# A change to a kernel

A Trainium2 kernel in raw Bass. Each change is traced through the code before it is run; then its result is given, and at the end why.

## The inputs

From the reference program:

~~~python
kernel_name = 'mk_vit_tower_d1_tok_img4096_r4_1325e6'
~~~

The reference program's inputs, by name, type and shape:

~~~text
x: float32 [16, 128, 64, 2]
L0_tok_log_dt: float32 [128, 2]
L0_tok_Lambda: float32 [64, 2]
L0_attn_weight: float32 [1024, 1024]
L0_attn_mask: int32 [1024, 1024]
L0_ffn_W_base: float32 [1024, 1024]
L0_ffn_b_base: float32 [1024]
L0_ffn_W_router: float32 [8, 1024]
L0_ffn_b_router: float32 [8]
L0_ffn_lora_A: float32 [8, 1024, 16]
L0_ffn_lora_B: float32 [8, 16, 1024]
~~~

## The kernel

This version passes the check below. Parts that the changes do not touch are left out, as marked.

~~~python
import concourse.bass as bass
from concourse import mybir
from contextlib import ExitStack
C, H, N, L = 16, 128, 64, 1024
E, R = 8, 16
P = 128
HT = P // C
TILES = H // HT
KC = L // P
HALF = 512
NA, NB1, NB0 = 8, 8, 16
NM = NA + NB0 + NB1
SA, SB0, SB1 = slice(0, NA), slice(NA, NA + NB0), slice(NA + NB0, NM)
CAT = E * R + E
NWT = L // P
LN_EPS, REC_EPS = 1e-5, 1e-7
K_ID, K_BLK, K_MUL, K_OFF, K_COL = 0, P, 2 * P, 2 * P + NM, 2 * P + 2 * NM
COL_G, COL_H, COL_S, COL_NS, COL_BX, COL_BY, COL_HALF, COL_BQ, COL_EPS = range(9)
K_ALL = K_COL + 9
ROUND = 12582912.0
TWO_PI = 6.28318500518798828125
INV_TWO_PI = 0.15915494309189535
LOG2E, LN2_HI, LN2_LO = 1.4426950408889634, 0.693359375, -2.12194440054690583e-4
DT_STEPS = 14
ROUNDS = (slice(0, 2 * HT), slice(2 * HT, H))
ARG_STEPS, Q_NORM, Q_STEPS = 2, 10, 12
# ... lines 27 to 43 left out
def build_vit_tower(nc, x, log_dt, lam, w_attn, mask, w_base, b_base, w_router, b_router, lora_a, lora_b,
                    consts, out):
    F, FR, I32, BF = mybir.dt.float32, mybir.dt.float32r, mybir.dt.int32, mybir.dt.bfloat16
    ALU, ACT, AX = mybir.AluOpType, mybir.ActivationFunctionType, mybir.AxisListType
    with ExitStack() as ctx:
        def sb(name, shape, dt=F):
            return ctx.enter_context(nc.sbuf_tensor(name, shape, dt))
        def sb_twice(raw_name, raw_shape, raw_dt, name, shape):
            with nc.sbuf_tensor(raw_name, raw_shape, raw_dt) as raw:
                pass
            return raw, sb(name, shape, FR)
        def ps(name, shape):
            return ctx.enter_context(nc.psum_tensor(name, shape, F))
        def sem(name):
            return ctx.enter_context(nc.semaphore(name))
# ... lines 59 to 66 left out
        bias_r = sb("bias_r", [P, E])
# ... lines 68 to 95 left out
        st1, st2 = sb("st1", [P, 8]), sb("st2", [P, 2, 8])
# ... lines 97 to 100 left out
        mask_sum = sb("mask_sum", [P, NWT, L // 32])
        acc_a = ps("acc_a", [P, L])
        acc_b = ps("acc_b", [P, L])
        turnp = ps("turnp", [P, L])
        small = ps("small", [P, HALF])
        xps = ps("xps", [P, HALF])
        consts_in, ldt_in, lam_in, bias_in, lora_in, lorb_in, rt_in, x_in = (sem(n) for n in (
            "consts_in", "ldt_in", "lam_in", "bias_in", "lora_in", "lorb_in", "rt_in", "x_in"))
        wa_in = [sem(f"wa_in{j}") for j in range(NWT)]
        wb_in = [sem(f"wb_in{j}") for j in range(NWT)]
        mask_in = [sem(f"mask_in{j}") for j in range(NWT)]
        out_stored = [sem("out_stored0"), sem("out_stored1")]
        dt_step, dt_t, turn_step, arg_step, arg_a, arg_f = (sem(n) for n in (
            "dt_step", "dt_t", "turn_step", "arg_step", "arg_a", "arg_f"))
# ... lines 115 to 131 left out
        h2t_ready, h2t_hi, h2t_lo, cat_ready, gate_chain, hw_ready = (sem(n) for n in (
            "h2t_ready", "h2t_hi", "h2t_lo", "cat_ready", "gate_chain", "hw_ready"))
# ... lines 134 to 137 left out
        def col(i):
            return kst[:, K_COL + i:K_COL + i + 1]
# ... lines 140 to 145 left out
        cat_raw = wr_raw[:, :, 1, :]
        slot = [b[:, 2 * H * i:2 * H * (i + 1)].rearrange("p (s h) -> p s h", s=2)
                for b in (lb_raw, bias) for i in range(4)]
        def block_bank(j):
            bank = acc_a[:, HALF:L] if j % 2 else acc_a[:, 0:HALF] if j < NWT // 2 else small
            return bank[:, 0:L // 32]
        BY_POOL = (6,)
        CENTRE_LAST = 2
        HK = KC // 2
        def raw_half(i):
            return wa_raw[:, i // 2, (i % 2) * HALF:(i % 2 + 1) * HALF]
        def half_bank(i):
            return acc_b[:, (i % 2) * HALF:(i % 2 + 1) * HALF]
# ... lines 159 to 166 left out
        LOOP = range(2, TILES - 4)
        def steps(eng, step):
            with eng.Fori(0, len(LOOP) // 2) as i:
                for u in range(2):
                    step(i * 2 + (LOOP.start + u), (LOOP.start + u) % 2)
            for t in range(LOOP.stop, TILES):
                step(t, t % 2)
# ... lines 174 to 180 left out
        def real(t):
            return not isinstance(t, int) or 0 <= t < TILES
# ... lines 183 to 188 left out
        def x1_of(t):
            return (x2_hi, x2_lo) if at(t, 0) else (x1_hi, x1_lo)
        block = ctx.enter_context(nc.Block())
        @block.sync
        def _(sp):
            def load_x(t):
                if later(t, 1):
                    sp.wait_ge(x_twice, t)
                sp.dma_start(xn[:, :, :].rearrange("p n r -> p (n r)"), x_v[t]).then_inc(x_in, 16)
            sp.dma_start(ldt[:, :], log_dt).then_inc(ldt_in, 16)
            for j in range(NWT):
                sp.dma_start(mask_rows[j], mask[j * P:(j + 1) * P, :]).then_inc(mask_in[j], 16)
                sp.dma_start(wa_rows[j], w_attn[j * P:(j + 1) * P, :]).then_inc(wa_in[j], 16)
            load_x(1)
            for j in range(NWT):
                sp.dma_start(wb_rows[j], w_base[j * P:(j + 1) * P, :]).then_inc(wb_in[j], 16)
            for k in range(KC):
                sp.dma_start(cat_raw[:, k, 0:E * R].rearrange("p (e r) -> p e r", e=E), lora_v[k]).then_inc(lora_in, 16)
            load_x(2)
            sp.dma_start(bias_r[:, :], b_router.partition_broadcast(P)).then_inc(bias_in, 16)
            sp.wait_ge(q_ready, len(ROUNDS))
            sp.dma_start(lb_raw[:, :], lora_b.rearrange("e r l -> (e r) l")).then_inc(lorb_in, 16)
            sp.dma_start(bias[:, :], b_base.partition_broadcast(P)).then_inc(bias_in, 16)
            load_x(3)
            load_x(4)
            def store(t, par, cols=slice(0, L)):
                sp.dma_start(out_v[t][:, :, cols], h2[par][:, cols]).then_inc(out_stored[par], 16)
            sp.wait_ge(out_ready, 1)
            store(0, 0)
            def step(t, par):
                if real(t + 3):
                    load_x(t + 3)
                sp.wait_ge(out_ready, t)
                store(t - 1, 1 - par)
            steps(sp, step)
            for n in range(2):
                sp.wait_ge(out_ready, TILES + n)
                store(TILES - 1, 1, slice(n * HALF, (n + 1) * HALF))
            sp.wait_ge(out_stored[0], 8 * TILES)
            sp.wait_ge(out_stored[1], 8 * TILES + 16)
        @block.tensor
        def _(pe):
            def block_sums(j):
                pe.wait_ge(mask_summed, j + 1)
                if j >= 2:
                    pe.wait_ge(wa_masked, j - 1)
                pe.matmul(block_bank(j), kst[:, K_BLK:K_BLK + P], mask_sum[:, j, :],
                          start=True, stop=True).then_inc(blk_ready, 1)
            def dt_transposes():
                pe.wait_ge(consts_in, 16)
                pe.wait_ge(dt_step, DT_STEPS)
                for r in range(2):
                    mm = pe.transpose(small[:, r * P:(r + 1) * P], dt_p[:, r:r + 1].to_broadcast([P, P]), ident)
                mm.then_inc(dt_t, 1)
            def wa_transposes(j):
                if j < CENTRE_LAST:
                    pe.wait_ge(wa_centred, j + 1)
                else:
                    pe.wait_ge(wa_centred_last, j + 1 - CENTRE_LAST)
                for i in (2 * j, 2 * j + 1):
                    if i >= 2:
                        pe.wait_ge(wa_high, i - 1)
                        if (i - 2) // 2 in BY_POOL:
                            pe.wait_ge(wa_copied, raws(i - 1))
                        else:
                            pe.wait_ge(wa_low_direct, i - 1 - raws(i - 1))
                    for k in range(HK):
                        c = (i % 2 * HK + k) * P
                        mm = pe.transpose(half_bank(i)[:, k * P:(k + 1) * P], wa_rows[j][:, c:c + P], ident)
                    mm.then_inc(wa_t, 1)
            def wa_rows_ready(n):
                pe.wait_ge(wa_high, 2 * n)
                pe.wait_ge(wa_low, raws(2 * n) // 2)
                pe.wait_ge(wa_low_direct, 2 * n - raws(2 * n))
            def wb_half(i):
                j = i // 2
                if i >= 2:
                    pe.wait_ge(wb_high, i - 1)
                    pe.wait_ge(wb_low, i - 1)
                else:
                    pe.wait_ge(wa_high, 2 * NWT)
                    pe.wait_ge(wa_copied, raws(2 * NWT))
                    pe.wait_ge(wa_low_direct, 2 * NWT - raws(2 * NWT))
                pe.wait_ge(wb_in[j], 16)
                for k in range(HK):
                    c = (i % 2 * HK + k) * P
                    mm = pe.transpose(half_bank(i)[:, k * P:(k + 1) * P], wb_rows[j][:, c:c + P], ident)
                mm.then_inc(wb_t, 1)
            def x_transposes(t):
                pe.wait_ge(x_twice, t + 1)
                if later(t, 1):
                    pe.wait_ge(v_ready, t)
                for r in range(2):
                    mm = pe.transpose(xps[:, r * P:(r + 1) * P], xd[:, r, :, :].rearrange("p d n -> p (d n)"), ident)
                mm.then_inc(w_ready, 1)
            def k_transposed(t):
                pe.wait_ge(v_ready, t + 1)
                pe.wait_ge(b_ready, t + 1)
                for h in range(HT):
                    mm = pe.matmul(turnp[:, h * P:(h + 1) * P], b_sb[:, h, :, :].rearrange("p x y -> p (x y)"),
                                   v_sb[:, h, :, :].rearrange("p a c -> p (a c)"), start=True, stop=True)
                mm.then_inc(kt_ready, 1)
            def k_rows(t):
                pe.wait_ge(kt_hi, t + 1)
                pe.wait_ge(kt_copied, t + 1)
                for k in range(KC):
                    mm = pe.transpose(turnp[:, k * P:(k + 1) * P], kt_full[:, k, :], ident)
                mm.then_inc(h1_ready, 1)
            def h2_transposes(t, par):
                pe.wait_ge(h2_centred, t + 1)
                for k in range(KC):
                    mm = pe.transpose(turnp[:, k * P:(k + 1) * P], h2[par][:, k * P:(k + 1) * P], ident)
                mm.then_inc(h2t_ready, 1)
# ... lines 302 to 306 left out
            def product(acc, hi, lo, w_hi, w_lo, k, first, last, halves=(0, 1)):
# ... lines 308 to 310 left out
                return mm
            def first_attention(n, chunks, beside=None):
                for k in chunks:
                    mm = product(acc_a, x2_hi[:, k, :], x2_lo[:, k, :], wa_hi, wa_lo, k, k == 0, k == KC - 1, (n,))
                    if n == 1 and k == KC - 1:
                        mm.then_inc(attn_ready, 1)
                    if beside is not None and k in beside:
                        wb_half(beside[k])
            def lora_router(t):
                x_hi, x_lo = x2_of(t)
                for k in range(KC):
                    pe.matmul(small[:, 0:2 * CAT], x_hi[:, k, :], wr[:, k, :, :].rearrange("p s n -> p (s n)"),
                              start=k == 0, stop=False)
                    mm = pe.matmul(small[:, 0:CAT], x_lo[:, k, :], wr[:, k, 0, :], start=False, stop=k == KC - 1)
                mm.then_inc(cat_ready, 1)
            def gated_transpose(t):
                pe.wait_ge(hw_ready, t + 1)
                pe.transpose(small[:, 0:P], hw_sb[:, :, :].rearrange("p e r -> p (e r)"), ident).then_inc(hwt_ready, 1)
            def base(t, k, halves=(0, 1)):
                x_hi, x_lo = x2_of(t)
                product(acc_b, x_hi[:, k, :], x_lo[:, k, :], wb_hi, wb_lo, k, k == 0, False, halves)
            def experts(halves=(0, 1)):
                product(acc_b, hw_hi[:, :], hw_lo[:, :], lb_hi, lb_lo, None, False, True, halves).then_inc(ffn_ready, 1)
            def attention(t, k):
                mm = product(acc_a, x1_hi[:, k, :], x1_lo[:, k, :], wa_hi, wa_lo, k, k == 0, k == KC - 1)
                if k == KC - 1:
                    mm.then_inc(attn_ready, 1)
# ... lines 338 to 355 left out
                        h2_transposes(t, par)
                    if k == KC - 2:
                        gated_transpose(t - 1)
                    base(t - 1, k)
                pe.wait_ge(hwt_lo, t)
                experts()
            dt_transposes()
            x_transposes(0)
            block_sums(0)
            block_sums(1)
            block_sums(2)
            wa_transposes(0)
            k_transposed(0)
            wa_transposes(1)
            block_sums(3)
            wa_transposes(2)
            k_rows(0)
            block_sums(4)
            wa_transposes(3)
            block_sums(5)
            x_transposes(1)
            block_sums(6)
            wa_transposes(4)
            pe.wait_ge(kt_lo, 1)
            wa_rows_ready(NWT // 2)
            first_attention(0, range(0, 3))
            block_sums(7)
            wa_transposes(5)
            first_attention(0, range(3, 6))
            wa_transposes(6)
            first_attention(0, range(6, KC))
            wa_transposes(7)
            pe.wait_ge(rt_in, 16)
            pe.transpose(small[:, HALF - rt_rows:HALF], rt_stage, ident[0:rt_rows, 0:rt_rows]).then_inc(rt_t, 1)
            pe.wait_ge(h1_copied, 1)
            k_transposed(1)
            x_transposes(2)
            wa_rows_ready(NWT)
            first_attention(1, range(KC), {1: 0, 2: 1, 4: 2, 6: 3})
            k_rows(1)
            wb_half(4)
            wb_half(5)
            pe.wait_ge(h2_ready, 1)
            pe.wait_ge(kt_lo, 2)
            half = {0: 6, 1: 7, 2: 8, 3: 9, 4: 10, 5: 11, 6: 12, 7: 13}
            for k in range(KC):
                attention(1, k)
                if k == KC // 2:
                    pe.wait_ge(h1_copied, 2)
                    h2_transposes(0, 0)
                wb_half(half[k])
            wb_half(14)
            wb_half(15)
            pe.wait_ge(h2t_lo, 1)
            k_transposed(2)
            pe.wait_ge(cat_lo, 1)
            lora_router(0)
            pe.wait_ge(wb_high, 2 * NWT)
            pe.wait_ge(wb_low, 2 * NWT)
            for k in range(KC):
                if k == 2:
                    x_transposes(3)
                if k == KC // 2:
                    k_rows(2)
                if k == KC - 2:
                    gated_transpose(0)
                base(0, k)
            pe.wait_ge(lorb_lo, 1)
            pe.wait_ge(hwt_lo, 1)
            experts()
            steps(pe, step)
            pe.wait_ge(h2t_lo, TILES)
            pe.wait_ge(hwt_lo, TILES - 1)
            lora_router(TILES - 1)
# ... lines 430 to 441 left out
        def _(act):
            def q_tanh(r):
                hs = ROUNDS[r]
                act.wait_ge(arg_a, r + 1)
                act.activation(slot[5][:, :, hs], slot[1][:, :, hs], ACT.Tanh, scale=0.5).then_inc(tanh_done, 1)
            def q_sines(r):
                hs = ROUNDS[r]
                act.wait_ge(arg_f, r + 1)
                act.activation(slot[6][:, :, hs], slot[2][:, :, hs], ACT.Sin, scale=TWO_PI)
                act.activation(slot[7][:, :, hs], slot[2][:, :, hs], ACT.Sin, scale=TWO_PI / 2).then_inc(half_sines, 1)
            def wa_centre(j):
                act.wait_ge(wa_masked, j + 1)
                act.activation(wa_neg[:, j:j + 1], wa_sum[:, j:j + 1], ACT.Copy, scale=-1.0 / L).then_inc(wa_mean, 1)
                act.wait_ge(wa_mean, j + 1)
                act.activation(wa_rows[j], wa_rows[j], ACT.Identity, bias=wa_neg[:, j:j + 1]).then_inc(wa_centred, 1)
            def wa_copies(j):
                for i in (2 * j, 2 * j + 1):
                    act.wait_ge(wa_t, i + 1)
                    act.activation(half_of(wa_hi, i), half_bank(i), ACT.Copy).then_inc(wa_high, 1)
                    if j in BY_POOL:
                        act.activation(raw_half(i), half_bank(i), ACT.Copy).then_inc(wa_copied, 1)
            def wb_highs(i):
                act.wait_ge(wb_t, i + 1)
                if i == 0:
                    act.wait_ge(mask_summed, NWT)
                act.activation(half_of(wb_hi, i), half_bank(i), ACT.Copy).then_inc(wb_high, 1)
            def x_rows_twice(t):
                act.wait_ge(x_in, t * 16 + 16)
                if later(t, 1):
                    act.wait_ge(w_ready, t)
                for r in range(2):
                    op = act.activation(xd[:, r, :, :], xn[:, :, r].unsqueeze(1).to_broadcast([P, 2, N]), ACT.Copy)
                op.then_inc(x_twice, 1)
            def exponentials(t):
                act.wait_ge(tab_exponent, t + 1)
                if later(t, 1):
                    act.wait_ge(b_ready, t)
                act.activation(er_t[:, :, :], er_t[:, :, :], ACT.Exp).then_inc(tab_exp, 1)
            def sines(t):
                act.wait_ge(tab_phase, t + 1)
                g_a, g_b0 = g_t[:, :, 0:NA], g_t[:, :, NA:NA + NB0]
                h_a, h_b0 = h_t[:, :, 0:NA], h_t[:, :, NA:NA + NB0]
                act.activation(xy[:, 0], g_a, ACT.Sin, scale=-TWO_PI, bias=col(COL_BX))
                act.activation(xy[:, 1], h_a, ACT.Sin, scale=col(COL_S), bias=col(COL_BY))
                act.activation(pp[:, 0], a_t[:, :, :], ACT.Sin, scale=-TWO_PI, bias=col(COL_HALF))
                act.activation(pp[:, 1], u_t[:, :, SB1], ACT.Sin, scale=col(COL_S))
                act.activation(qq[:, 0], g_b0, ACT.Sin, scale=col(COL_S), bias=col(COL_BX))
                act.activation(qq[:, 1], h_b0, ACT.Sin, scale=col(COL_NS), bias=col(COL_BQ))\
                    .then_inc(tab_sin, 1)
            def exp_and_sin(t):
                exponentials(t)
                sines(t)
            def k_high(t):
                by_head = turnp[:, :].rearrange("p (h a c) -> p h a c", h=HT, a=NA)
                act.wait_ge(kt_ready, t + 1)
                act.activation(kt_full.rearrange("p a (h c) -> p h a c", c=C), by_head, ACT.Copy).then_inc(kt_copied, 1)
                if later(t, 2):
                    act.wait_ge(attn_ready, t)
                act.activation(x1_of(t)[0][:, :, :].rearrange("p a (h c) -> p h a c", c=C), by_head, ACT.Copy)\
                    .then_inc(kt_hi, 1)
            def h2_deviation(t, par):
                s = st2[:, par, :]
                act.wait_ge(h2_ready, t + 1)
                act.activation(s[:, 1:2], s[:, 0:1], ACT.Copy, scale=-1.0 / L).then_inc(h2_mean, 1)
                act.wait_ge(h2_mean, t + 1)
                act.activation(h2[par][:, :], h2[par][:, :], ACT.Identity, bias=s[:, 1:2]).then_inc(h2_centred, 1)
                act.wait_ge(h2_centred, t + 1)
                act.activation(junk[:, :], h2[par][:, :], ACT.Square, accum_out=s[:, 2:3]).then_inc(h2_square, 1)
                act.wait_ge(h2_square, t + 1)
                act.activation(s[:, 3:4], s[:, 2:3], ACT.Sqrt, scale=1.0 / L, bias=col(COL_EPS)).then_inc(h2_dev, 1)
            def k_copy(t):
                act.wait_ge(h1_ready, t + 1)
                if later(t, 1):
                    act.wait_ge(h2_ready, t)
                act.activation(h1[:, :], turnp[:, :], ACT.Copy, accum_out=st1[:, 0:1]).then_inc(h1_copied, 1)
            def k_deviation(t):
                act.wait_ge(h1_copied, t + 1)
                act.activation(st1[:, 1:2], st1[:, 0:1], ACT.Copy, scale=-1.0 / L).then_inc(h1_stat, 1)
                act.wait_ge(h1_stat, t * 2 + 1)
                act.activation(junk[:, :], h1[:, :], ACT.Square, bias=st1[:, 1:2], accum_out=st1[:, 2:3]).then_inc(h1_stat, 1)
                act.wait_ge(h1_stat, t * 2 + 2)
                act.activation(st1[:, 3:4], st1[:, 2:3], ACT.Sqrt, scale=1.0 / L, bias=col(COL_EPS)).then_inc(h1_dev, 1)
            def h2_high(t):
                act.wait_ge(h2t_ready, t + 1)
                act.activation(x2_of(t)[0][:, :, :].rearrange("p k n -> p (k n)"), turnp[:, :], ACT.Copy)\
                    .then_inc(h2t_hi, 1)
            def gated_high(t):
                act.wait_ge(hwt_ready, t + 1)
                act.activation(hw_hi[:, :], small[:, 0:P], ACT.Copy).then_inc(hwt_hi, 1)
            def step(t, par):
                act.wait_ge(ffn_ready, t - 1)
                h2_high(t - 1)
                if real(t + 2):
                    x_rows_twice(t + 2)
                    exp_and_sin(t + 2)
                if real(t + 1):
                    k_high(t + 1)
                h2_deviation(t, par)
                if real(t + 1):
                    k_copy(t + 1)
                    k_deviation(t + 1)
                gated_high(t - 1)
            act.dma_start(kst[:, :], consts).then_inc(consts_in, 16)
            act.dma_start(lam_sb[0:N, :], lam).then_inc(lam_in, 16)
            act.dma_start(lam_sb[N:P, :], lam).then_inc(lam_in, 16)
            act.dma_start(xn[:, :, :].rearrange("p n r -> p (n r)"), x_v[0]).then_inc(x_in, 16)
            act.dma_start(rt_stage, w_router.rearrange("e (k p) -> (e k) p", p=P)).then_inc(rt_in, 16)
            act.wait_ge(consts_in, 16)
            act.activation(junk[:, 0:1], col(COL_EPS), ACT.Exp)
            x_rows_twice(0)
            q_tanh(0)
            exponentials(0)
            q_sines(0)
            sines(0)
            wa_centre(0)
            wa_copies(0)
            wa_centre(1)
            k_high(0)
            wa_copies(1)
            wa_copies(2)
            k_copy(0)
            wa_copies(3)
            x_rows_twice(1)
            q_tanh(1)
            exponentials(1)
            q_sines(1)
            sines(1)
            wa_copies(4)
            wa_copies(5)
            k_deviation(0)
            wa_copies(6)
            wa_copies(7)
            x_rows_twice(2)
            wb_highs(0)
            wb_highs(1)
            k_high(1)
            wb_highs(2)
            wb_highs(3)
            exponentials(2)
            sines(2)
            wb_highs(4)
            wb_highs(5)
            k_copy(1)
            h2_deviation(0, 0)
            wb_highs(6)
            k_deviation(1)
            for i in range(7, 11):
                wb_highs(i)
            h2_high(0)
            for i in range(11, 16):
                wb_highs(i)
            act.wait_ge(lora_in, 16 * KC)
            act.wait_ge(rt_copied, 1)
            act.activation(wr[:, :, 0, :], cat_raw, ACT.Copy).then_inc(cat_hi, 1)
            k_high(2)
            h2_deviation(1, 1)
            act.wait_ge(lorb_in, 16)
            act.activation(lb_hi[:, :], lb_raw[:, :], ACT.Copy).then_inc(lorb_hi, 1)
            x_rows_twice(3)
            exp_and_sin(3)
            k_copy(2)
            k_deviation(2)
            gated_high(0)
            steps(act, step)
            act.wait_ge(attn_ready, TILES)
            h2_high(TILES - 1)
            gated_high(TILES - 1)
        @block.gpsimd
        def _(pool):
            def parameters(r):
# ... lines 612 to 657 left out
                pool.tensor_tensor(qi[:, hs], b0, m1, ALU.mult).then_inc(q_ready, 1)
            def table_b(t):
                pool.wait_ge(b_chain, t * 3 + 1)
                if t > 0:
                    pool.wait_ge(h1_ready, t)
                    pool.wait_ge(kt_lo, t)
                pool.tensor_tensor(whole(b_sb), *b_factors(0), ALU.mult).then_inc(b_chain, 1)
                pool.tensor_tensor(b_terms(h2[1]), *b_factors(1), ALU.mult).then_inc(b_chain, 1)
                pool.wait_ge(b_chain, t * 3 + 3)
                pool.tensor_tensor(whole(b_sb), whole(b_sb), b_terms(h2[1]), ALU.add).then_inc(b_ready, 1)
            def wa_centre(j):
                pool.wait_ge(wa_masked, j + 1)
                pool.tensor_scalar(wa_neg[:, j:j + 1], wa_sum[:, j:j + 1], -1.0 / L, 0.0, ALU.mult, ALU.add)\
                    .then_inc(wa_mean_last, 1)
                pool.wait_ge(wa_mean_last, j + 1 - CENTRE_LAST)
                pool.tensor_scalar(wa_rows[j], wa_rows[j], 1.0, wa_neg[:, j:j + 1], ALU.mult, ALU.add)\
                    .then_inc(wa_centred_last, 1)
            def wa_lows(j):
                pool.wait_ge(wa_copied, raws(2 * j + 2))
                pool.tensor_tensor(wa_lo[:, j], wa_rows[j].rearrange("p (k n) -> p k n", n=P), wa_hi[:, j].bitcast(F),
                                   ALU.subtract).then_inc(wa_low, 1)
            parameters(0)
            table_b(0)
            wa_centre(2)
            wa_centre(3)
            wa_centre(4)
            wa_centre(5)
            wa_centre(6)
            wa_centre(7)
            table_b(1)
            wa_lows(6)
            parameters(1)
            table_b(2)
            pool.wait_ge(cat_hi, 1)
            pool.tensor_tensor(wr[:, :, 1, :], cat_raw, wr[:, :, 0, :].bitcast(F), ALU.subtract).then_inc(cat_lo, 1)
            pool.wait_ge(lorb_hi, 1)
            pool.tensor_tensor(lb_lo[:, :], lb_raw[:, :], lb_hi[:, :].bitcast(F), ALU.subtract).then_inc(lorb_lo, 1)
            def add_bias(t, par):
                pool.wait_ge(h2t_ready, t + 1)
                pool.wait_ge(h2_dev, t + 1)
                pool.tensor_tensor(h2[par][:, :], h2[par][:, :], st2[:, par, 1:2].to_broadcast([P, L]), ALU.subtract)\
                    .then_inc(mean_added, 1)
                pool.wait_ge(mean_added, t + 1)
                pool.tensor_tensor(h2[par][:, :], h2[par][:, :], bias[:, :], ALU.add).then_inc(bias_added, 1)
            def step(t, par):
                add_bias(t - 1, 1 - par)
            pool.wait_ge(bias_in, 32)
            add_bias(0, 0)
            steps(pool, step)
            add_bias(TILES - 1, 1)
        @block.vector
        def _(dve):
            def chained(s, base):
# ... lines 711 to 716 left out
            def dt_exponential():
                link = chained(dt_step, 0)
                x_, k_, r_, p_, w_ = (b[:, :] for b in (ldt, dt_k, dt_r, dt_p, dt_w))
                dve.wait_ge(ldt_in, 16)
                link(dve.tensor_scalar(k_, x_, LOG2E, ROUND, ALU.mult, ALU.add))
                link(dve.tensor_scalar(k_, k_, ROUND, None, ALU.subtract))
# ... lines 723 to 730 left out
            def signs():
                dve.wait_ge(lam_in, 32)
                dve.tensor_scalar(gt[:, :], lam_sb[:, 0:1], 0.0, None, ALU.is_gt).then_inc(turn_step, 1)
                dve.wait_ge(turn_step, 1)
                dve.tensor_scalar(neg_gt[:, :], gt[:, :], -1.0, None, ALU.mult)
                dve.tensor_scalar(flip[:, :], gt[:, :], -2.0, 1.0, ALU.mult, ALU.add).then_inc(turn_step, 1)
                dve.wait_ge(consts_in, 16)
                dve.wait_ge(turn_step, 2)
                dve.scalar_tensor_tensor(mul[:, :], kst[:, K_OFF:K_OFF + NM], neg_gt[:, 0:1], kst[:, K_MUL:K_MUL + NM],
                                         ALU.mult, ALU.add)
            def dec_and_turn():
# ... lines 742 to 746 left out
                dve.wait_ge(turn_step, 4)
            def q_arguments(r):
                link = chained(arg_step, r * ARG_STEPS)
                hs = ROUNDS[r]
                a_, f_, k_ = slot[1], slot[2], slot[3]
                dve.tensor_scalar(a_[:, 0, hs], dec[:, hs], flip[:, 0:1], None, ALU.mult)
                dve.tensor_scalar(a_[:, 1, hs], dec[:, hs], flip[:, 0:1], float(L), ALU.mult, ALU.mult).then_inc(arg_a, 1)
                dve.tensor_scalar(f_[:, 0, hs], turn[:, hs], flip[:, 0:1], None, ALU.mult)
                link(dve.tensor_scalar(f_[:, 1, hs], turn[:, hs], flip[:, 0:1], float(L), ALU.mult, ALU.mult))
                link(dve.tensor_scalar(k_[:, :, hs], f_[:, :, hs], ROUND, -ROUND, ALU.add, ALU.add))
                dve.tensor_tensor(f_[:, :, hs], f_[:, :, hs], k_[:, :, hs], ALU.subtract).then_inc(arg_f, 1)
            def reciprocal_of_tanh(r):
                hs = ROUNDS[r]
                dve.wait_ge(tanh_done, r + 1)
                dve.wait_ge(arg_f, r + 1)
                dve.tensor_scalar(slot[3][:, :, hs], slot[5][:, :, hs], -0.5, 0.5, ALU.mult, ALU.add).then_inc(tanh_step, 1)
                dve.wait_ge(tanh_step, r + 1)
                dve.reciprocal(slot[3][:, :, hs], slot[3][:, :, hs]).then_inc(tanh_reciprocal, 1)
            def reciprocal_of_norm(r):
                dve.wait_ge(qstep, r * Q_STEPS + Q_NORM)
                dve.reciprocal(slot[1][:, 1, ROUNDS[r]], slot[1][:, 0, ROUNDS[r]]).then_inc(norm_reciprocal, 1)
            def mask_sums(j):
                dve.wait_ge(mask_in[j], 16)
                dve.tensor_reduce(mask_sum[:, j, :], mask_rows[j].rearrange("p (k b) -> p k b", b=32), AX.X, ALU.add)\
                    .then_inc(mask_summed, 1)
            def wa_mask(j):
                dve.wait_ge(blk_ready, j + 1)
                dve.wait_ge(wa_in[j], 16)
                blocks = block_bank(j).unsqueeze(2).to_broadcast([P, L // 32, 32])
                rows = wa_rows[j].rearrange("p (k b) -> p k b", b=32)
                dve.scalar_tensor_tensor(rows, blocks, 0.0, rows, ALU.is_gt, ALU.mult, accum_out=wa_sum[:, j:j + 1])\
                    .then_inc(wa_masked, 1)
            def wa_lows(j):
                for i in (2 * j, 2 * j + 1):
                    dve.wait_ge(wa_high, i + 1)
                    dve.tensor_tensor(half_of(wa_lo, i), half_bank(i), half_of(wa_hi, i).bitcast(F), ALU.subtract)\
                        .then_inc(wa_low_direct, 1)
            def wb_lows(i):
                dve.wait_ge(wb_high, i + 1)
                dve.wait_ge(wb_t, i + 1)
                dve.tensor_tensor(half_of(wb_lo, i), half_bank(i), half_of(wb_hi, i).bitcast(F), ALU.subtract)\
                    .then_inc(wb_low, 1)
# ... lines 789 to 792 left out
            def phases(t):
                link = chained(tab_chain, t * 3)
                heads = bass.ds(t * HT, HT)
                m = mul[:, :].unsqueeze(1).to_broadcast([P, HT, NM])
                dve.tensor_tensor(er_t[:, :, :], over_j(dec[:, heads], NM), m, ALU.mult).then_inc(tab_exponent, 1)
                link(dve.tensor_tensor(u_t[:, :, :], over_j(turn[:, heads], NM), m, ALU.mult))
                link(dve.tensor_scalar(k_t, u_t[:, :, :], ROUND, -ROUND, ALU.add, ALU.add))
                link(dve.tensor_tensor(u_t[:, :, :], u_t[:, :, :], k_t, ALU.subtract))
                ab = u_t[:, :, 0:NA + NB0]
                dve.scalar_tensor_tensor(g_t, ab, col(COL_G), ab, ALU.mult, ALU.max)
                dve.scalar_tensor_tensor(h_t, ab, col(COL_H), ab, ALU.mult, ALU.max)
                dve.scalar_tensor_tensor(a_t[:, :, :], u_t[:, :, SB1], -1.0, u_t[:, :, SB1], ALU.mult, ALU.max)\
                    .then_inc(tab_phase, 1)
            def table_v(t):
                heads = bass.ds(t * HT, HT)
                def q(v):
                    return v[:, heads].unsqueeze(1).unsqueeze(3).to_broadcast([P, 2, HT, NA])
                def w(r):
                    rows = xps[:, r * P:(r + 1) * P].rearrange("p (h c) -> p h c", c=C)
                    return rows.unsqueeze(2).to_broadcast([P, HT, NA, C])
                def u(i):
                    return u12[:, i].unsqueeze(3).to_broadcast([P, HT, NA, C])
                tmp4 = tmp[:, :].rearrange("p (h a c) -> p h a c", h=HT, a=NA)
                dve.wait_ge(tab_sin, t + 1)
                if not later(t, 3):
                    dve.wait_ge(q_ready, 1 if t < 2 else 2)
                dve.tensor_tensor(whole(xy), whole(xy), decay(SA, NA), ALU.mult).then_inc(v_chain, 1)
                dve.wait_ge(v_chain, t * 4 + 1)
                dve.tensor_tensor(whole(t1), whole(xy), q(qr), ALU.mult)
                dve.tensor_tensor(whole(t2), whole(xy), q(qi), ALU.mult).then_inc(v_chain, 1)
                dve.wait_ge(v_chain, t * 4 + 2)
                dve.tensor_tensor(u12[:, 0], t1[:, 0], t2[:, 1], ALU.add)
                dve.tensor_tensor(u12[:, 1], t1[:, 1], t2[:, 0], ALU.subtract).then_inc(v_chain, 1)
                dve.wait_ge(w_ready, t + 1)
                if later(t, 1):
                    dve.wait_ge(kt_ready, t)
                    dve.wait_ge(b_ready, t)
                dve.wait_ge(v_chain, t * 4 + 3)
                dve.tensor_tensor(whole(v_sb), w(0), u(0), ALU.mult)
                dve.tensor_tensor(tmp4, w(1), u(1), ALU.mult).then_inc(v_chain, 1)
                dve.wait_ge(v_chain, t * 4 + 4)
                dve.tensor_tensor(whole(v_sb), whole(v_sb), tmp4, ALU.add).then_inc(v_ready, 1)
            def decay_b(t):
                dve.wait_ge(tab_sin, t + 1)
                dve.tensor_tensor(whole(pp), whole(pp), decay(SB1, NB1), ALU.mult)
                dve.tensor_tensor(whole(qq), whole(qq), decay(SB0, NB0), ALU.mult).then_inc(b_chain, 1)
            def table_b(t):
                decay_b(t)
                dve.wait_ge(h1_ready, t)
                dve.wait_ge(kt_lo, t)
                dve.wait_ge(v_ready, t + 1)
                dve.wait_ge(b_chain, t * 3 + 1)
                dve.tensor_tensor(whole(b_sb), *b_factors(0), ALU.mult)
                dve.tensor_tensor(b_terms(tmp), *b_factors(1), ALU.mult).then_inc(b_chain, 2)
                dve.wait_ge(b_chain, t * 3 + 3)
                dve.tensor_tensor(whole(b_sb), whole(b_sb), b_terms(tmp), ALU.add).then_inc(b_ready, 1)
            def k_low(t):
                dve.wait_ge(kt_copied, t + 1)
                dve.wait_ge(kt_hi, t + 1)
                hi, lo = x1_of(t)
                if at(t, 2):
                    dve.wait_ge(attn_ready, t)
                dve.tensor_tensor(lo[:, :, :], kt_full, hi[:, :, :].bitcast(F), ALU.subtract).then_inc(kt_lo, 1)
# ... lines 856 to 865 left out
            def attention_residual(t, par):
                dve.wait_ge(attn_ready, t + 1)
                dve.wait_ge(rs1_chain, t * 4 + 4)
                dve.scalar_tensor_tensor(h2[par][:, :], acc_a[:, :], st1[:, 4:5], h1[:, :], ALU.mult, ALU.add,
                                         accum_out=st2[:, par, 0:1]).then_inc(h2_ready, 1)
            def gates(t, par):
                link = chained(gate_chain, t * 9)
                z, cnt, tot, inv, cand, w = (gs[:, i, :] for i in range(6))
                z_j = z.unsqueeze(1).to_broadcast([P, E, E])
                z_i = z.unsqueeze(2).to_broadcast([P, E, E])
                dve.wait_ge(cat_ready, t + 1)
                dve.wait_ge(rs2_chain, t * 4 + 4)
                link(dve.tensor_copy(cat[:, :], small[:, CAT:2 * CAT]))
                link(dve.tensor_tensor(cat[:, :], small[:, 0:CAT], cat[:, :], ALU.add))
                link(dve.scalar_tensor_tensor(z, cat[:, E * R:CAT], st2[:, par, 4:5], bias_r[:, :], ALU.mult, ALU.add))
                link(dve.tensor_tensor(gate[:, 0], z_j, z_i, ALU.is_ge))
                dve.tensor_reduce(cnt, gate[:, 0], AX.X, ALU.add)
                link(dve.tensor_tensor(gate[:, 1], gate[:, 0], z_j, ALU.mult))
                dve.reciprocal(inv, cnt)
                link(dve.tensor_reduce(tot, gate[:, 1], AX.X, ALU.add))
                link(dve.scalar_tensor_tensor(cand, tot, -1.0, inv, ALU.add, ALU.mult))
                link(dve.tensor_reduce(tau[:, :], cand, AX.X, ALU.max))
                link(dve.tensor_scalar(w, z, tau[:, 0:1], 0.0, ALU.subtract, ALU.max))
                dve.tensor_tensor(hw_sb[:, :, :], cat[:, 0:E * R].rearrange("p (e r) -> p e r", e=E),
                                  w.unsqueeze(2).to_broadcast([P, E, R]), ALU.mult).then_inc(hw_ready, 1)
            def h2_low(t):
                dve.wait_ge(h2t_hi, t + 1)
                hi, lo = x2_of(t)
                dve.tensor_tensor(lo[:, :, :].rearrange("p k n -> p (k n)"), turnp[:, :],
                                  hi[:, :, :].bitcast(F).rearrange("p k n -> p (k n)"), ALU.subtract)\
                    .then_inc(h2t_lo, 1)
            def gated_low(t):
                dve.wait_ge(hwt_hi, t + 1)
                dve.tensor_tensor(hw_lo[:, :], small[:, 0:P], hw_hi[:, :].bitcast(F), ALU.subtract).then_inc(hwt_lo, 1)
            def result(t, par, cols=slice(0, L)):
                dve.wait_ge(bias_added, t + 1)
                h = h2[par][:, cols]
                dve.scalar_tensor_tensor(h, acc_b[:, cols], st2[:, par, 4:5], h, ALU.mult, ALU.add).then_inc(out_ready, 1)
            def h1_reciprocal(t):
                reciprocal_deviation(st1, h1_dev, rs1_chain, t)
            def h2_reciprocal(t, par):
                reciprocal_deviation(st2[:, par, :], h2_dev, rs2_chain, t)
            def step(t, par):
# ... lines 909 to 923 left out
                if at(t, TILES - 1):
                    h2_low(t)
                dve.wait_ge(ffn_ready, t)
                result(t - 1, 1 - par)
            dt_exponential()
            signs()
            dec_and_turn()
            q_arguments(0)
            phases(0)
            reciprocal_of_tanh(0)
            mask_sums(0)
            mask_sums(1)
            wa_mask(0)
            mask_sums(2)
            decay_b(0)
            wa_mask(1)
            reciprocal_of_norm(0)
            table_v(0)
            wa_lows(0)
            mask_sums(3)
            wa_mask(2)
            mask_sums(4)
            wa_mask(3)
            q_arguments(1)
            k_low(0)
            wa_lows(1)
            phases(1)
            wa_lows(2)
            mask_sums(5)
            wa_mask(4)
            mask_sums(6)
            wa_lows(3)
            wa_mask(5)
            reciprocal_of_tanh(1)
            mask_sums(7)
            wa_mask(6)
            wa_lows(4)
            wa_mask(7)
            wa_lows(5)
            decay_b(1)
            table_v(1)
            wa_lows(7)
            h1_reciprocal(0)
            dve.wait_ge(rt_t, 1)
            dve.tensor_copy(cat_raw[:, :, E * R:CAT],
                            small[:, HALF - rt_rows:HALF].rearrange("p (e k) -> p k e", e=E)).then_inc(rt_copied, 1)
            wb_lows(0)
            wb_lows(1)
            k_low(1)
            phases(2)
            wb_lows(2)
            wb_lows(3)
            attention_residual(0, 0)
            wb_lows(4)
            wb_lows(5)
            decay_b(2)
            h1_reciprocal(1)
            reciprocal_of_norm(1)
            for i in range(6, 10):
                wb_lows(i)
            table_v(2)
            wb_lows(10)
            h2_low(0)
            for i in range(11, 2 * NWT):
                wb_lows(i)
            dve.wait_ge(b_ready, 3)
            attention_residual(1, 1)
            phases(3)
            dve.wait_ge(bias_in, 32)
            h2_reciprocal(0, 0)
            k_low(2)
            gates(0, 0)
            table_v(3)
            gated_low(0)
            dve.wait_ge(ffn_ready, 1)
            result(0, 0)
            steps(dve, step)
            h2_reciprocal(TILES - 1, 1)
            gates(TILES - 1, 1)
            gated_low(TILES - 1)
# ... lines 1004 to 1006 left out
_INS = ['x', 'L0_tok_log_dt', 'L0_tok_Lambda', 'L0_attn_weight', 'L0_attn_mask', 'L0_ffn_W_base', 'L0_ffn_b_base',
        'L0_ffn_W_router', 'L0_ffn_b_router', 'L0_ffn_lora_A', 'L0_ffn_lora_B']
def kernel(**inputs):
# ... lines 1010 to 1018 left out
    for name, a in arrays.items():
        args.append(nc.dram_tensor(name, a.shape, _mybir.dt.from_np(a.dtype), kind="ExternalInput").ap())
    out = nc.dram_tensor("out", (C, H, L), _mybir.dt.float32, kind="ExternalOutput").ap()
# ... lines 1022 to 1024 left out
~~~

## The check

Each version is built for the chip and then run in the instruction-level simulator with its race detector on. The run must end, and the outputs must be finite and agree with the reference within bounds. A version can fail by a data race, a semaphore race, a deadlock, NaN or inf, wrong values, a read of memory that it has not written, or a refusal by the build. The simulator fills memory that was never written with NaN and refuses most reads of bytes that still belong to an earlier tile.

## Change 1, to the kernel above

~~~diff
--- before.py
+++ after.py
@@ -149,7 +149,7 @@
         def block_bank(j):
             bank = acc_a[:, HALF:L] if j % 2 else acc_a[:, 0:HALF] if j < NWT // 2 else small
             return bank[:, 0:L // 32]
-        BY_POOL = (6,)
+        BY_POOL = (1, 3, 4, 6)
         CENTRE_LAST = 2
         HK = KC // 2
         def raw_half(i):
@@ -359,67 +359,69 @@
                     base(t - 1, k)
                 pe.wait_ge(hwt_lo, t)
                 experts()
+            block_sums(0)
             dt_transposes()
             x_transposes(0)
-            block_sums(0)
+            wa_transposes(0)
             block_sums(1)
             block_sums(2)
-            wa_transposes(0)
+            block_sums(3)
+            wa_transposes(1)
+            block_sums(4)
+            wa_transposes(2)
+            block_sums(5)
+            wa_transposes(3)
+            wa_transposes(4)
             k_transposed(0)
-            wa_transposes(1)
-            block_sums(3)
-            wa_transposes(2)
+            block_sums(6)
+            x_transposes(1)
             k_rows(0)
-            block_sums(4)
-            wa_transposes(3)
-            block_sums(5)
-            x_transposes(1)
-            block_sums(6)
-            wa_transposes(4)
+            wa_transposes(5)
+            block_sums(7)
             pe.wait_ge(kt_lo, 1)
             wa_rows_ready(NWT // 2)
             first_attention(0, range(0, 3))
-            block_sums(7)
-            wa_transposes(5)
+            wa_transposes(6)
             first_attention(0, range(3, 6))
-            wa_transposes(6)
+            wa_transposes(7)
             first_attention(0, range(6, KC))
-            wa_transposes(7)
             pe.wait_ge(rt_in, 16)
             pe.transpose(small[:, HALF - rt_rows:HALF], rt_stage, ident[0:rt_rows, 0:rt_rows]).then_inc(rt_t, 1)
+            wb_half(0)
             pe.wait_ge(h1_copied, 1)
             k_transposed(1)
+            wb_half(1)
+            wa_rows_ready(NWT)
+            first_attention(1, range(KC), {1: 2, 3: 3, 4: 4, 5: 5, 6: 6, 7: 7})
             x_transposes(2)
-            wa_rows_ready(NWT)
-            first_attention(1, range(KC), {1: 0, 2: 1, 4: 2, 6: 3})
+            wb_half(8)
             k_rows(1)
-            wb_half(4)
-            wb_half(5)
             pe.wait_ge(h2_ready, 1)
             pe.wait_ge(kt_lo, 2)
-            half = {0: 6, 1: 7, 2: 8, 3: 9, 4: 10, 5: 11, 6: 12, 7: 13}
+            half = {1: 9, 3: 10, 4: 11, 5: 12, 6: 13}
             for k in range(KC):
                 attention(1, k)
                 if k == KC // 2:
                     pe.wait_ge(h1_copied, 2)
                     h2_transposes(0, 0)
-                wb_half(half[k])
+                if k in half:
+                    wb_half(half[k])
             wb_half(14)
             wb_half(15)
             pe.wait_ge(h2t_lo, 1)
-            k_transposed(2)
             pe.wait_ge(cat_lo, 1)
             lora_router(0)
             pe.wait_ge(wb_high, 2 * NWT)
             pe.wait_ge(wb_low, 2 * NWT)
             for k in range(KC):
                 if k == 2:
+                    k_transposed(2)
+                if k == KC // 2:
                     x_transposes(3)
-                if k == KC // 2:
-                    k_rows(2)
                 if k == KC - 2:
                     gated_transpose(0)
                 base(0, k)
+            k_rows(2)
             pe.wait_ge(lorb_lo, 1)
             pe.wait_ge(hwt_lo, 1)
             experts()
@@ -499,12 +501,14 @@
                     act.wait_ge(attn_ready, t)
                 act.activation(x1_of(t)[0][:, :, :].rearrange("p a (h c) -> p h a c", c=C), by_head, ACT.Copy)\
                     .then_inc(kt_hi, 1)
-            def h2_deviation(t, par):
+            def h2_centre(t, par):
                 s = st2[:, par, :]
                 act.wait_ge(h2_ready, t + 1)
                 act.activation(s[:, 1:2], s[:, 0:1], ACT.Copy, scale=-1.0 / L).then_inc(h2_mean, 1)
                 act.wait_ge(h2_mean, t + 1)
                 act.activation(h2[par][:, :], h2[par][:, :], ACT.Identity, bias=s[:, 1:2]).then_inc(h2_centred, 1)
+            def h2_deviation(t, par):
+                s = st2[:, par, :]
                 act.wait_ge(h2_centred, t + 1)
                 act.activation(junk[:, :], h2[par][:, :], ACT.Square, accum_out=s[:, 2:3]).then_inc(h2_square, 1)
                 act.wait_ge(h2_square, t + 1)
@@ -536,6 +540,7 @@
                     exp_and_sin(t + 2)
                 if real(t + 1):
                     k_high(t + 1)
+                h2_centre(t, par)
                 h2_deviation(t, par)
                 if real(t + 1):
                     k_copy(t + 1)
@@ -549,59 +554,64 @@
             act.wait_ge(consts_in, 16)
             act.activation(junk[:, 0:1], col(COL_EPS), ACT.Exp)
             x_rows_twice(0)
+            wa_centre(0)
+            wa_copies(0)
             q_tanh(0)
             exponentials(0)
             q_sines(0)
             sines(0)
-            wa_centre(0)
-            wa_copies(0)
             wa_centre(1)
-            k_high(0)
             wa_copies(1)
             wa_copies(2)
-            k_copy(0)
+            x_rows_twice(1)
             wa_copies(3)
-            x_rows_twice(1)
+            wa_copies(4)
             q_tanh(1)
+            k_high(0)
             exponentials(1)
             q_sines(1)
             sines(1)
-            wa_copies(4)
+            k_copy(0)
             wa_copies(5)
-            k_deviation(0)
             wa_copies(6)
             wa_copies(7)
+            k_deviation(0)
+            wb_highs(0)
             x_rows_twice(2)
-            wb_highs(0)
             wb_highs(1)
             k_high(1)
             wb_highs(2)
             wb_highs(3)
+            wb_highs(4)
             exponentials(2)
+            for i in range(5, 9):
+                wb_highs(i)
             sines(2)
-            wb_highs(4)
-            wb_highs(5)
+            wb_highs(9)
+            h2_centre(0, 0)
             k_copy(1)
-            h2_deviation(0, 0)
-            wb_highs(6)
-            k_deviation(1)
-            for i in range(7, 11):
-                wb_highs(i)
-            h2_high(0)
-            for i in range(11, 16):
-                wb_highs(i)
             act.wait_ge(lora_in, 16 * KC)
             act.wait_ge(rt_copied, 1)
             act.activation(wr[:, :, 0, :], cat_raw, ACT.Copy).then_inc(cat_hi, 1)
-            k_high(2)
-            h2_deviation(1, 1)
+            wb_highs(10)
+            wb_highs(11)
+            k_deviation(1)
+            h2_high(0)
+            wb_highs(12)
+            wb_highs(13)
+            h2_deviation(0, 0)
+            wb_highs(14)
+            wb_highs(15)
             act.wait_ge(lorb_in, 16)
             act.activation(lb_hi[:, :], lb_raw[:, :], ACT.Copy).then_inc(lorb_hi, 1)
+            k_high(2)
+            h2_centre(1, 1)
+            gated_high(0)
+            k_copy(2)
+            k_deviation(2)
+            h2_deviation(1, 1)
             x_rows_twice(3)
             exp_and_sin(3)
-            k_copy(2)
-            k_deviation(2)
-            gated_high(0)
             steps(act, step)
             act.wait_ge(attn_ready, TILES)
             h2_high(TILES - 1)
@@ -677,19 +687,22 @@
                 pool.tensor_tensor(wa_lo[:, j], wa_rows[j].rearrange("p (k n) -> p k n", n=P), wa_hi[:, j].bitcast(F),
                                    ALU.subtract).then_inc(wa_low, 1)
             parameters(0)
-            table_b(0)
             wa_centre(2)
             wa_centre(3)
             wa_centre(4)
+            table_b(0)
+            wa_lows(1)
+            wa_lows(3)
             wa_centre(5)
+            wa_lows(4)
             wa_centre(6)
             wa_centre(7)
             table_b(1)
             wa_lows(6)
             parameters(1)
-            table_b(2)
             pool.wait_ge(cat_hi, 1)
             pool.tensor_tensor(wr[:, :, 1, :], cat_raw, wr[:, :, 0, :].bitcast(F), ALU.subtract).then_inc(cat_lo, 1)
+            table_b(2)
             pool.wait_ge(lorb_hi, 1)
             pool.tensor_tensor(lb_lo[:, :], lb_raw[:, :], lb_hi[:, :].bitcast(F), ALU.subtract).then_inc(lorb_lo, 1)
             def add_bias(t, par):
@@ -927,74 +940,74 @@
                 result(t - 1, 1 - par)
             dt_exponential()
             signs()
+            mask_sums(0)
             dec_and_turn()
+            wa_mask(0)
+            mask_sums(1)
             q_arguments(0)
             phases(0)
             reciprocal_of_tanh(0)
-            mask_sums(0)
-            mask_sums(1)
-            wa_mask(0)
             mask_sums(2)
-            decay_b(0)
             wa_mask(1)
-            reciprocal_of_norm(0)
-            table_v(0)
+            mask_sums(3)
             wa_lows(0)
-            mask_sums(3)
             wa_mask(2)
             mask_sums(4)
             wa_mask(3)
-            q_arguments(1)
-            k_low(0)
-            wa_lows(1)
-            phases(1)
-            wa_lows(2)
+            reciprocal_of_norm(0)
             mask_sums(5)
             wa_mask(4)
+            decay_b(0)
+            wa_lows(2)
+            table_v(0)
             mask_sums(6)
-            wa_lows(3)
+            q_arguments(1)
             wa_mask(5)
-            reciprocal_of_tanh(1)
+            phases(1)
             mask_sums(7)
             wa_mask(6)
-            wa_lows(4)
+            k_low(0)
             wa_mask(7)
             wa_lows(5)
             decay_b(1)
             table_v(1)
             wa_lows(7)
+            reciprocal_of_tanh(1)
+            wb_lows(0)
+            phases(2)
+            wb_lows(1)
+            wb_lows(2)
             h1_reciprocal(0)
+            wb_lows(3)
+            wb_lows(4)
             dve.wait_ge(rt_t, 1)
             dve.tensor_copy(cat_raw[:, :, E * R:CAT],
                             small[:, HALF - rt_rows:HALF].rearrange("p (e k) -> p k e", e=E)).then_inc(rt_copied, 1)
-            wb_lows(0)
-            wb_lows(1)
             k_low(1)
-            phases(2)
-            wb_lows(2)
-            wb_lows(3)
+            wb_lows(5)
+            wb_lows(6)
             attention_residual(0, 0)
-            wb_lows(4)
-            wb_lows(5)
-            decay_b(2)
-            h1_reciprocal(1)
+            wb_lows(7)
+            wb_lows(8)
             reciprocal_of_norm(1)
-            for i in range(6, 10):
-                wb_lows(i)
+            wb_lows(9)
             table_v(2)
             wb_lows(10)
+            wb_lows(11)
+            decay_b(2)
             h2_low(0)
-            for i in range(11, 2 * NWT):
+            for i in range(12, 2 * NWT):
                 wb_lows(i)
+            h2_reciprocal(0, 0)
+            h1_reciprocal(1)
+            gates(0, 0)
+            k_low(2)
+            gated_low(0)
             dve.wait_ge(b_ready, 3)
             attention_residual(1, 1)
             phases(3)
+            table_v(3)
             dve.wait_ge(bias_in, 32)
-            h2_reciprocal(0, 0)
-            k_low(2)
-            gates(0, 0)
-            table_v(3)
-            gated_low(0)
             dve.wait_ge(ffn_ready, 1)
             result(0, 0)
             steps(dve, step)
~~~

### Trace

1. Hunks in order.
- `BY_POOL` becomes (1, 3, 4, 6). It touches `raws`, `wa_copied`, `wa_low`, `wa_low_direct`, and `raw_half` slots 1, 3, 4, 6.
- PE start-up is reordered: `block_sums(0)` goes first, the `wa_transposes`, `wb_half` and `first_attention` interleave changes, and `k_transposed(2)`, `x_transposes(3)` and `k_rows(2)` move inside or behind `base(0, k)`. Banks: `acc_a`, `acc_b`, `small`, `turnp`, `xps`.
- ACT: `h2_deviation` is split into `h2_centre` and the rest, the loop `step` calls both, and the prologue is reordered.
- Pool: `wa_lows(1)`, `wa_lows(3)` and `wa_lows(4)` are added, `table_b(0)` comes later, and `cat_lo` comes before `table_b(2)`.
- DVE: the prologue is reordered, `wa_lows(1)`, `wa_lows(3)` and `wa_lows(4)` are removed, and the `bias_in` wait now follows `gates(0, 0)`.

2. Does `block_sums(0)` read `kst` before it lands? PE's own `wait_ge(consts_in, 16)` sits in `dt_transposes`, now later. `block_sums(0)` waits `mask_summed >= 1`. DVE issues `mask_sums(0)` after `signs()`, which contains `dve.wait_ge(consts_in, 16)`. The order therefore passes through DVE, and the read is covered.

3. `BY_POOL` counts, taking `raws(n)` as the halves below n that belong to Pool (its body is left out).
- `wa_transposes(1)`: i=2 and 3 wait direct 1 and 2, from `wa_lows(0)`.
- `wa_transposes(2)`: `wa_copied` 1 and 2.
- `wa_transposes(3)`: direct 5-2=3 and 4, from DVE `wa_lows(2)`.
- `wa_transposes(4)`: copied 3 and 4. `wa_transposes(5)`: copied 5 and 6.
- `wa_transposes(6)`: direct 11-6=5 and 6, from `wa_lows(5)`.
- `wa_transposes(7)`: copied 7 and 8.
- `wa_rows_ready(4)`: high 8, low 2 (Pool 1 and 3), direct 4. `wa_rows_ready(8)`: low 4, direct 8.

All totals agree with the calls present.

4. Could ACT's raw copy overwrite rows PE still reads? `raw_half(2j)` covers columns 0 to 511 after `wa_t` for that half, while the second half reads columns 512 to 1023. They are disjoint.

5. Banks of the block sums. j=4 uses `small` after `wa_masked >= 3`, which is after `dec_and_turn` on DVE. j=6 waits `wa_masked >= 5`, so `wa_mask(4)` has read. `first_attention(0)` writes the first bank of `acc_a`, whose last reader `wa_mask(2)` precedes `wa_transposes(2)`. `block_sums(7)` uses the other bank. The router transpose into `small` follows `wa_transposes(7)`, hence `wa_masked` 8.

6. First stretch for a cycle. DVE `reciprocal_of_tanh(0)` needs ACT `q_tanh(0)`, behind `wa_copies(0)`, which needs `wa_mask(0)`, issued earlier on DVE. PE's `block_sums(2)` needs `mask_sums(2)`, just after that. Pool `wa_centre(4)` needs `wa_masked` 5, and DVE reaches `wa_mask(4)` before `table_v(0)`. It then runs `table_b(0)`, which releases `k_transposed(0)`. ACT `wa_copies(4)` precedes `k_high(0)`, and PE issues `wa_transposes(4)` before `k_transposed(0)`. This stretch advances.

7. The `wb` halves. `wb_half(i)` waits `wb_high` and `wb_low >= i-1`. For i=8 that is 7, and DVE `wb_lows(6)` precedes `attention_residual(0, 0)`. `attn_ready` 1 comes at k=7 of `first_attention(1)`, after half 7, which needs low 6. For i=10, low 9 is `wb_lows(8)`. For i=11, low 10 follows `reciprocal_of_norm(1)`, fed by `parameters(1)`, whose body is left out. Half 14 needs low 13, after `h2_low(0)`, which needs ACT `h2_high(0)`, behind highs 10 and 11. No cycle appears.

8. Reuse of `h2` and `turnp`. ACT `h2_centre(0, 0)` has `h2_ready` 1 before `h2_transposes(0, 0)`. The later Square reads the same `h2[0]` and waits `h2_centred`. Pool's `add_bias` waits `h2_dev`, so the later Square stays ahead of its in-place write. `k_transposed(2)` still comes after `h2t_lo` 1.

9. Who orders `bias_r` before `gates(0, 0)`? Gates reads `bias_r[:, :]`. Its DMA increments `bias_in`. DVE's only wait, `dve.wait_ge(bias_in, 32)`, now sits after `table_v(3)`. Pool's wait comes just before `add_bias(0, 0)`, and ACT's `lora_in` wait is for other DMAs. The Trainium skill's DMA page says that DMAs on one queue are not ordered and only the full completion count shows the data has landed. No printed path supplies that count before gates. This access is unordered, although the load was issued very early and its bytes would normally be there.

10. The last ACT prologue stretch against DVE. ACT runs `k_high(2)`, `h2_centre(1, 1)`, `gated_high(0)`, `k_copy(2)`, `k_deviation(2)`, `h2_deviation(1, 1)`, `x_rows_twice(3)`. DVE runs `gates(0, 0)`, `k_low(2)`, `gated_low(0)`, the `b_ready` wait, `attention_residual(1, 1)`. `h2_centre(1, 1)` does `act.wait_ge(h2_ready, 2)`. `h2_ready` is incremented only by `attention_residual`: value 1 for t=0, value 2 for t=1. On DVE the second stands behind `gated_low(0)`, which does `dve.wait_ge(hwt_hi, 1)`. `hwt_hi` is incremented only in `gated_high`, and ACT's first is behind `h2_centre(1, 1)`. ACT waits for DVE and DVE waits for ACT. Both streams issue in order, so neither passes.

11. Could a hidden line break this? The prologue calls and both helpers are printed in full, and `step` runs only later. The old order had `attention_residual(1, 1)` before `gates` and `gated_low(0)`, so `h2_ready` 2 did not depend on `hwt_hi`.

12. A second cycle through PE. At k=4 of `base(0, k)`, `x_transposes(3)` waits `x_twice >= 4`. ACT's `x_rows_twice(3)` follows `gated_high(0)`, which waits `hwt_ready` 1. PE raises that in `gated_transpose(0)` at k=6, after k=4. This cycle is also closed, independently of the first.

13. Weighing. Two circular waits hold on every schedule, at `h2_centre(1, 1)`/`gated_low(0)` and at `x_transposes(3)`/`gated_high(0)`. The `bias_r` read is a lost ordering slightly earlier in DVE's stream. A detector that flags it on the spot would name a data race instead. As the hang is certain whatever the timing, the forecast is that the run stops with ACT, DVE and PE waiting on each other, with the race on `bias_r` as the main alternative.

Verdict before the run: it deadlocks (chance of passing: 2 in 100).

### Result

The version failed with a data race.

~~~text
RaceCondition: Single-core race (core 0)
READ(bias_r) without proper synchronization with prior op WRITE(bias_r) that updates bias_in to 16, but this READ only waited on bias_in >= 0. The prior op is SDMA packets on HWDGE queue of SP (qSPDynamicHW) engines 0,1,2,3,4,5,6,7,8,9,10,11,12,13,14,15 (#35 on engine 0).
Prior Instruction I-89 :  SP DMACopy out=[dt.float32@bias_r_set:[[8, 128], [1, 8]]] in=[dt.float32@in_L0_ffn_b_router_set:[[0, 128], [1, 8]]] queue=qSPDynamicHW mode=Copy oob_is_err=True cce_op=AluOpType.bypass single_packet=False ant_dge_precooked=True  update:S[bias_in]+=16
Current Instruction I-2668 : DVE TensorScalarPtr wait:S[gate_chain]>=2 out=[dt.float32@gs_set:[[48, 128], [1, 8]]] in=[dt.float32@cat_set+128:[[136, 128], [1, 8]], dt.float32@st2_set+4:[[16, 128], [1, 1]], dt.float32@bias_r_set:[[8, 128], [1, 8]]] op0=AluOpType.mult reverse0=False op1=AluOpType.add reverse1=False apply_transpose=False is_tensor_scalar_addr=False is_scalar_tensor_tensor=True is_tensor_tensor_scan=False negate_second_output=False  update:S[gate_chain]++1
~~~

## Trying a fix

Step 9 found it: I-2668 in `gates(0, 0)` reads `bias_r` having waited `bias_in` >= 0, against I-89's 16. The repair needs the shared total, 32, before `gates`. The circular waits of steps 10 and 12 are next; prologue orders that `step` likely relies on return.

~~~diff
--- before.py
+++ after.py
@@ -606,10 +606,10 @@
             act.activation(lb_hi[:, :], lb_raw[:, :], ACT.Copy).then_inc(lorb_hi, 1)
             k_high(2)
+            x_rows_twice(3)
             h2_centre(1, 1)
+            k_copy(2)
             gated_high(0)
-            k_copy(2)
             k_deviation(2)
             h2_deviation(1, 1)
-            x_rows_twice(3)
             exp_and_sin(3)
             steps(act, step)
@@ -1001,12 +1001,12 @@
             h2_reciprocal(0, 0)
             h1_reciprocal(1)
+            dve.wait_ge(b_ready, 3)
+            attention_residual(1, 1)
+            dve.wait_ge(bias_in, 32)
             gates(0, 0)
             k_low(2)
             gated_low(0)
-            dve.wait_ge(b_ready, 3)
-            attention_residual(1, 1)
             phases(3)
             table_v(3)
-            dve.wait_ge(bias_in, 32)
             dve.wait_ge(ffn_ready, 1)
             result(0, 0)
~~~

The full count 32 now precedes the `bias_r` read. `h2_ready` 2 no longer waits for `hwt_hi`, and `x_twice` 4 precedes both `gated_high(0)` and `k_copy(2)`, so PE reaches `gated_transpose(0)` and `k_rows(2)`. With `k_copy(2)` ahead of `gated_high(0)`, `hwt_lo` 1 again implies `h1_copied` 3, as before the change. The left-out parts of PE and DVE `step` may still rely on another lost order; that is the main risk. Chance of passing: 76 in 100.

The patched version passed the check.

The run confirms that no race or deadlock remains in the simulator; the patched version was not run on a chip. It cures the fault but over-orders. The wait for 32 also holds `gates(0, 0)` for the `bias` load, as in the original kernel. The excess is that `gated_high(0)` now waits behind `k_copy(2)`, which guesses at left-out `step` lines. `gates(0, 0)` loses its place ahead of `attention_residual(1, 1)`. No run tested the hunks alone.

## Why change 1 failed

The rule comes from the Trainium skill's DMA page: only the full completion count shows that a DMA's data has landed. The original kernel kept its wait for 32 ahead of `gates(0, 0)`. A wait for 16 on the shared `bias_in` right before `gates(0, 0)` would have been ambiguous, because the `bias` load raises it too and nothing orders that load behind the `bias_r` load's completion or behind that wait.

A chip has no printed ordering here either, so stale bytes could be read, and the circular waits would hang it (not run).

The trace in hindsight. Step 13 went wrong. Step 9 had found the exact pair and stated that "No printed path supplies that count before gates", but step 13 ranked the hang first "as the hang is certain whatever the timing". It treated the race as something a detector might or might not flag. The missing order is just as independent of timing, and it is met first.

The printed code shows this. `gates(0, 0)` stands before `gated_low(0)` on DVE. Its `cat_ready` comes from `lora_router(0)`, which PE issues before `base(0, k)` and so before `x_transposes(3)`. Its `h2_dev` comes from `h2_deviation(0, 0)`, which ACT issues before `h2_centre(1, 1)`. Neither circular wait can keep DVE from the `bias_r` read.

The cycles of steps 10 and 12 follow from the code, but the run stopped at the race, so no run showed them. The patched version has neither: `attention_residual(1, 1)` precedes `gated_low(0)` on DVE, and `x_rows_twice(3)` precedes `gated_high(0)` on ACT.

Steps 9, 10 and 12 hold. One order in step 7 is false: it puts `attn_ready` 1 "after half 7", but `first_attention` attaches the increment to the k=7 product and only then calls `wb_half(7)`. The increment therefore follows half 6, which needs low 5. Its finding of no cycle there is unaffected, because the true order asks for less.

To carry over. When a reordering moves a DMA wait below a read and also creates a circular wait, check whether, with the DMA already issued, the engines reach the unordered read before they block; if they do, a race detector reports the race first.
